# A change to a kernel

A Trainium2 kernel in raw Bass. Each change is traced through the code before it is run; then its result is given, and at the end why.

## The inputs

From the reference program:

~~~python
kernel_name = 'mk_lm_tower_d2_tok_ids256_r4_262116'
~~~

The reference program's inputs, by name, type and shape:

~~~text
x: int32 [16, 128]
L0_tok_emb: float32 [64, 128]
L0_tok_W_upd: float32 [128, 128]
L0_tok_b_upd: float32 [128]
L0_tok_W_f: float32 [128, 128]
L0_tok_b_f: float32 [128]
L0_tok_decay_param: float32 [1]
L0_tok_norm_g: float32 [128]
L0_tok_norm_b: float32 [128]
L0_tok_cms_ln_g: float32 [4, 128]
L0_tok_cms_ln_b: float32 [4, 128]
L0_tok_cms_W1: float32 [4, 128, 512]
L0_tok_cms_b1: float32 [4, 512]
L0_tok_cms_W2: float32 [4, 512, 128]
L0_tok_cms_b2: float32 [4, 128]
L0_tok_head_W: float32 [128, 64]
L0_tok_head_b: float32 [64]
L0_ffn_gate_w: float32 [64, 8]
L0_ffn_gate_b: float32 [8]
L0_ffn_w1: float32 [8, 64, 256]
L0_ffn_b1: float32 [8, 256]
L0_ffn_w2: float32 [8, 256, 64]
L0_ffn_b2: float32 [8, 64]
L1_attn_w_qkv: float32 [192, 64]
L1_attn_w_proj: float32 [64, 64]
L1_attn_b_proj: float32 [64]
L1_attn_rel_bias: float32 [127]
L1_ffn_router_w1: float32 [64, 32]
L1_ffn_router_b1: float32 [32]
L1_ffn_router_w2: float32 [32, 6]
L1_ffn_router_b2: float32 [6]
L1_ffn_expert_w1: float32 [6, 64, 64]
L1_ffn_expert_b1: float32 [6, 64]
L1_ffn_expert_w2: float32 [6, 64, 64]
L1_ffn_expert_b2: float32 [6, 64]
L1_ffn_expert_w3: float32 [6, 64, 64]
L1_ffn_expert_b3: float32 [6, 64]
~~~

## The kernel

This version passes the check below. Parts that the changes do not touch are left out, as marked.

~~~python
from contextlib import ExitStack
import numpy as np
import concourse.bass as bass
from concourse import mybir
F32 = mybir.dt.float32
F16 = mybir.dt.float16
I32 = mybir.dt.int32
U32 = mybir.dt.uint32
ALU = mybir.AluOpType
ACT = mybir.ActivationFunctionType
AX = mybir.AxisListType.X
P = 128
# ... lines 13 to 16 left out
class Ring:
    def __init__(self, banks, filled, freed):
        self.banks, self.filled, self.freed = banks, filled, freed
        self.at, self.readers = {}, []
    def add(self, key, reader):
        self.at[key] = len(self.readers)
        self.readers.append(reader)
    def bank(self, key):
        return self.banks[self.at[key] % len(self.banks)]
    def number(self, key):
        return self.at[key] + 1
    def wait_free(self, pe, key):
        before = self.at[key] - len(self.banks)
        if before >= 0:
            reader = self.readers[before]
            pe.wait_ge(self.freed[reader], self.readers[:before + 1].count(reader))
    def wait_read(self, eng, key):
        reader = self.readers[self.at[key]]
        eng.wait_ge(self.freed[reader], self.readers[:self.at[key] + 1].count(reader))
def build(nc, a, out):
    NB, S = a["x"].shape
    V, D = a["L0_tok_emb"].shape
    L, _, FF = a["L0_tok_cms_W1"].shape
    FC = FF // P
    _, E, W = None, *a["L0_ffn_gate_w"].shape[::-1]
    EF = a["L0_ffn_w1"].shape[2]
    EC = EF // P
    T = NB * S
    NT = T // P
    GT = 4
    NG = NT // GT
    GN = GT * P
# ... lines 49 to 54 stand in the diff
    HP = H1 // 2
    X, RH = a["L1_ffn_router_w1"].shape[0] and a["L1_ffn_expert_w1"].shape[0], a["L1_ffn_router_w1"].shape[1]
    XP = X // 2
    assert S == P and D == P and W == 64 and SLOTS % P == 0 and V == 64 and P == 2 * WS
    assert L == 4 and NG == 4
    STEP = [(0, 0), (0, 1), (0, 2), (0, 3), (1, 0), (1, 1), (1, 2), (2, 0), (2, 1), (1, 3), (3, 0), (3, 1),
# ... lines 61 to 115 stand in the diff
        def sem(name):
            return ctx.enter_context(nc.semaphore(name))
        ident = sb("ident", [P, P])
        ident16 = sb("ident16", [P, P], F16)
        tri = sb("tri", [P, P], F16)
        ones16 = sb("ones16", [P, P], F16)
        iota_v = sb("iota_v", [P, 1], I32)
        iota_vf = sb("iota_vf", [P, 1])
        not_zero = sb("not_zero", [V, 1])
        rank8 = sb("rank8", [P, E])
        rank6 = sb("rank6", [P, X])
# ... lines 127 to 134 stand in the diff
        relb = sb("relb", [P, WS])
        emb = sb("emb", [V, D])
        embf = sb("embf", [V, D])
        embT = sb("embT", [D, V])
# ... lines 139 to 154 left out
        NR = R_E1 + E * EC
        rows = sb("rows", [NR, P])
# ... lines 157 to 159 left out
        w1 = sb("w1", [D, L, FF])
# ... lines 161 to 193 left out
        stream = sb("stream", [P, 2, NT, D])
# ... lines 195 to 207 left out
        one = sb("one", [P, 1])
        neg_half = sb("neg_half", [P, GT])
        h = sb("h", [P, NT, W])
        ZB = 4
# ... lines 212 to 214 left out
        zs = sb("zs", [P, NT, RW], F16)
# ... lines 216 to 223 left out
        goh = sb("goh", [P, NT, E], F16)
        gex = sb("gex", [P, NT, E])
        gsum = sb("gsum", [P, NT])
        prob = sb("prob", [P, NT])
        pc = sb("pc", [P, NT, E])
        pos1 = sb("pos1", [P, NT])
        kept = sb("kept", [P, NT])
        base = sb("base", [P, NT])
# ... lines 232 to 238 stand in the diff
        w1p_flat = w1p[:, :, :, :].rearrange("p a l f -> p (a l f)").bitcast(F32)
        w2_flat = w2[:, :, :, :].rearrange("p l c d -> p (l c d)")
        hn_flat = hn[:, :, :].rearrange("p g n -> p (g n)")
# ... lines 242 to 248 stand in the diff
        yp = sb("yp", [P, GT, W])
        ya = sb("ya", [P, GT, W])
        yc = sb("yc", [P, GT, W])
# ... lines 252 to 275 left out
        shares = sb("shares", [P, 2, X, W])
# ... lines 277 to 293 left out
        wide = Ring(banks[0:4], sem("wide_filled"), {"act": sem("wide_freed_act"), "dve": sem("wide_freed_dve")})
        turn = Ring(banks[4:6], sem("turn_filled"), {"act": sem("turn_freed_act")})
        outp = Ring(banks[6:8], sem("outp_filled"), {"act": sem("outp_freed_act"), "dve": sem("outp_freed_dve")})
# ... lines 297 to 299 left out
        for what, n in PLAN:
# ... lines 301 to 324 left out
            if what == "head":
                outp.add(("head", n), "dve")
            if what == "score":
                wide.add(("s0", n), "act")
            if what == "context":
                outp.add(("ctx", n), "dve")
            if what == "gate":
                outp.add(("gate", n), "dve")
# ... lines 333 to 338 stand in the diff
            if e < E:
                wide.add(("em", e, 0), "act")
                wide.add(("em", e, 1), "dve")
            if e >= 1:
                outp.add(("ey", e - 1), "dve")
        for what, n in PLAN2:
            if what == "turn_a1":
# ... lines 346 to 371 left out
        LNS, NEXT, HT, ZT = [], [], [], []
        for what, n in PLAN:
# ... lines 374 to 389 left out
        for what, n in PLAN2:
# ... lines 391 to 407 left out
        in_emb, in_tok, in_rows, in_wf, in_norm = map(sem, ["in_emb", "in_tok", "in_rows", "in_wf", "in_norm"])
        in_w1 = [sem(f"in_w1_{i}") for i in range(L)]
        in_w2 = [sem(f"in_w2_{i}") for i in range(L)]
        in_b2, in_head, in_gate, in_exp, in_att, in_x1, in_xbd = map(
            sem, ["in_b2", "in_head", "in_gate", "in_exp", "in_att", "in_x1", "in_xbd"])
        zero_rows, scattered, ye_out, stored = map(sem, ["zero_rows", "scattered", "ye_out", "stored"])
        rows_back = [sem(f"rows_back_{k}") for k in range(XG)]
        gathered = [sem(f"gathered_{g}") for g in range(NG)]
        pool_step, ident_ready, const_ready, zeros_ready, xb_ready, rstd_ready, sd_ready, plo_ready, vlo_ready, parts_ready = map(
            sem, ["pool_step", "ident_ready", "const_ready", "zeros_ready", "xb_ready", "rstd_ready", "sd_ready",
                  "plo_ready", "vlo_ready", "parts_ready"])
# ... lines 419 to 426 stand in the diff
        act_step, keep_ready, hi_ready, tok16_ready, cols_ready, decay_exp, gex_ready, turned_w, vf_ready, pexp_ready, rh_ready, te_ready, tex_ready = map(
            sem, ["act_step", "keep_ready", "hi_ready", "tok16_ready", "cols_ready", "decay_exp", "gex_ready", "turned_w", "vf_ready",
                  "pexp_ready", "rh_ready", "te_ready", "tex_ready"])
# ... lines 430 to 437 left out
        def group(g):
            return slice(g * GT, (g + 1) * GT)
        block = ctx.enter_context(nc.Block())
        @block.sync
        def _(sp):
            sp.dma_start(tokens, row(a["x"].rearrange("b s -> (b s)"))).then_inc(in_tok, 16)
            sp.dma_start(emb[:, :], a["L0_tok_emb"]).then_inc(in_emb, 16)
            sp.dma_start(w_upd[:, :], a["L0_tok_W_upd"]).then_inc(in_emb, 16)
            sp.dma_start(b_upd[:, :], over_partitions(a["L0_tok_b_upd"], V)).then_inc(in_emb, 16)
            sp.dma_start(b_f[:, :], over_partitions(a["L0_tok_b_f"], V)).then_inc(in_emb, 16)
            sp.dma_start(w_f[:, :], a["L0_tok_W_f"]).then_inc(in_wf, 16)
            sp.dma_start(w1[:, 0, :], a["L0_tok_cms_W1"][0]).then_inc(in_w1[0], 16)
            sp.dma_start(w2[:, 0, :, :], a["L0_tok_cms_W2"][0].rearrange("(c p) d -> p c d", p=P)).then_inc(in_w2[0], 16)
            sp.dma_start(b2[:, :, :], over_partitions(a["L0_tok_cms_b2"])).then_inc(in_b2, 16)
            for i in range(1, L):
                sp.dma_start(w1[:, i, :], a["L0_tok_cms_W1"][i]).then_inc(in_w1[i], 16)
                sp.dma_start(w2[:, i, :, :], a["L0_tok_cms_W2"][i].rearrange("(c p) d -> p c d", p=P)).then_inc(in_w2[i], 16)
            sp.dma_start(head_w[:, :], a["L0_tok_head_W"]).then_inc(in_head, 16)
            sp.dma_start(head_b[:, :], over_partitions(a["L0_tok_head_b"])).then_inc(in_head, 16)
            sp.dma_start(gate_b[:, :], over_partitions(a["L0_ffn_gate_b"])).then_inc(in_gate, 16)
            sp.dma_start(r_b2[:, :], over_partitions(a["L1_ffn_router_b2"])).then_inc(in_gate, 16)
            sp.dma_start(qkv_rows[:, 0, :], a["L1_attn_w_qkv"][0:P, :]).then_inc(in_att, 16)
            sp.dma_start(qkv_rows[0:W, 1, :], a["L1_attn_w_qkv"][P:3 * W, :]).then_inc(in_att, 16)
            sp.dma_start(proj_rows[:, :], a["L1_attn_w_proj"]).then_inc(in_att, 16)
            rb = a["L1_attn_rel_bias"]
            sp.dma_start(relb_up[:, :], bass.AP(rb.tensor, rb.offset, [[1, WS], [1, WS]])).then_inc(in_att, 16)
            for i in range(2):
                half = slice(i * W, (i + 1) * W)
                sp.dma_start(wst[half, 0:C_E], a["L0_ffn_gate_w"]).then_inc(in_exp, 16)
                sp.dma_start(wst[half, C_E:C_Q].rearrange("d (e f) -> d e f", e=E), a["L0_ffn_w1"].rearrange("e d f -> d e f")).then_inc(in_exp, 16)
                sp.dma_start(wst[half, C_R:C_X], a["L1_ffn_router_w1"]).then_inc(in_x1, 16)
                sp.dma_start(wst[half, C_X:C_N].rearrange("d (e f) -> d e f", e=X), a["L1_ffn_expert_w1"].rearrange("e d f -> d e f")).then_inc(in_x1, 16)
                sp.dma_start(r_w2[i * RH:(i + 1) * RH, :], a["L1_ffn_router_w2"]).then_inc(in_x1, 16)
                sp.dma_start(bias_rows[32 * i:32 * i + 1, 0:W], row(a["L1_attn_b_proj"])).then_inc(in_x1, 16)
                sp.dma_start(bias_rows[32 * i:32 * i + 1, W:BN], row(a["L1_ffn_expert_b3"].rearrange("e w -> (e w)"))).then_inc(in_x1, 16)
            for e in range(E):
                sp.dma_start(e_w2[:, e, :, :], a["L0_ffn_w2"][e].rearrange("(c p) w -> p c w", p=P)).then_inc(in_exp, 16)
            sp.dma_start(e_b2[:, :, :], over_partitions(a["L0_ffn_b2"])).then_inc(in_exp, 16)
            sp.wait_ge(parts_ready, 3)
            for i in range(2):
                part = slice(i * W, (i + 1) * W)
                sp.dma_start(x_w2[part, :, part], a["L1_ffn_expert_w2"].rearrange("(q i) f g -> i f q g", i=2)[i]).then_inc(in_xbd, 16)
                sp.dma_start(x_w3[part, :, part], a["L1_ffn_expert_w3"].rearrange("(q i) f g -> i f q g", i=2)[i]).then_inc(in_xbd, 16)
            sp.wait_ge(scattered, 16 * NT)
# ... lines 482 to 490 stand in the diff
            sp.wait_ge(stored, 16 * NG)
        @block.gpsimd
        def _(pool):
            steps = [0]
            def link(ins):
                steps[0] += 1
                ins.then_inc(pool_step, 1)
                pool.wait_ge(pool_step, steps[0])
            def signal(ins, s, value):
                ins.then_inc(s, 1)
                pool.wait_ge(s, value)
            link(nc.gpsimd.memset(ident[:, :], 0.0))
            signal(nc.gpsimd.affine_select(out=ident[:, :], in_=ident[:, :], compare_op=ALU.not_equal, fill=1.0, base=0,
                                           pattern=[[-1, P]], channel_multiplier=1), ident_ready, 1)
            for i in range(2):
                link(nc.gpsimd.iota(iota_v[i * V:(i + 1) * V, :], pattern=[[0, 1]], base=0, channel_multiplier=1))
# ... lines 507 to 518 stand in the diff
                link(nc.gpsimd.affine_select(out=tri[:, :], in_=tri[:, :], compare_op=ALU.is_ge, fill=0.0, base=0,
# ... lines 520 to 527 stand in the diff
                link(nc.gpsimd.memset(headmask[:, :], 1.0 / WS16))
                for w in range(2):
                    part = headmask[w * W:(w + 1) * W, :]
                    link(nc.gpsimd.affine_select(out=part, in_=part, compare_op=ALU.is_ge, fill=0.0, base=0,
                                                 pattern=[[-HD, H1]], channel_multiplier=1))
                    link(nc.gpsimd.affine_select(out=part, in_=part, compare_op=ALU.is_ge, fill=0.0, base=HD - 1,
                                                 pattern=[[HD, H1]], channel_multiplier=-1))
# ... lines 535 to 542 left out
            def ln_root(key):
# ... lines 544 to 547 left out
                signal(nc.gpsimd.tensor_tensor(rstd[:, k % 2, :], ve[:, k % 2, :], neg_half[:, :], ALU.pow), rstd_ready, k + 1)
            def add_b2(n):
                i, g = STEP[n]
                k = NEXT.index(n)
                pool.wait_ge(x_ready, k + 1)
# ... lines 553 to 559 stand in the diff
                    ln_root(("c", AT[0, n - 2]))
                    add_b2(AT[0, n - 2])
                if what == "down" and STEP[n][0] + 1 < L:
                    m = AT[STEP[n][0] + 1, STEP[n][1]]
                    ln_root(("c", m))
                    add_b2(m)
                if what == "head":
                    ln_root(("a0", n))
                if what == "context":
                    ln_root(("f0", n))
                if what == "scatter":
                    pool.wait_ge(idx_ready, n + 1)
# ... lines 572 to 584 stand in the diff
                for i in range(2):
                    part = slice(i * WS, (i + 1) * WS)
                    at = slice(i * (HD + 1), i * (HD + 1) + HD)
                    signal(nc.gpsimd.tensor_tensor(vz[part, g % 2, 1, :, :, at], v5[part, :, :, i, :], vz[part, g % 2, 0, :, :, at], ALU.subtract),
                           vlo_ready, 2 * g + i + 1)
            def sub_max(t):
                pool.wait_ge(smx_ready, t + 1)
                if t >= 2:
                    pool.wait_ge(pexp_ready, t - 1)
                signal(nc.gpsimd.tensor_tensor(sd[:, t % 2, :, :], sm[:, t % 2, :, :], bc(smx[:, t % 2, :], WS), ALU.subtract), sd_ready, t + 1)
            def low_weights(t):
                pool.wait_ge(pexp_ready, t + 1)
                if t >= 2:
# ... lines 598 to 603 stand in the diff
                    low_values(n)
                if what == "scores":
                    sub_max(n)
                if what == "weights":
                    low_weights(n)
                if what == "project":
                    ln_root(("f1", n))
        @block.scalar
        def _(act):
            steps = [0]
            def link(ins):
                steps[0] += 1
                ins.then_inc(act_step, 1)
                act.wait_ge(act_step, steps[0])
            def copy(dst, src, scale=1.0):
                return nc.scalar.activation(dst, src, ACT.Copy, scale=scale)
# ... lines 620 to 632 left out
            for g in range(NG):
                c = slice(g * GN, (g + 1) * GN)
                copy(tokens16[:, c], tokens[:, c]).then_inc(tok16_ready, 1)
                if g == 0:
                    act.wait_ge(turn.filled, turn.number("emb"))
                    copy(embT[:, :], turn.bank("emb")[:, 0:V]).then_inc(turn.freed["act"], 1)
# ... lines 639 to 642 left out
            def keep(g):
                c = slice(g * GN, (g + 1) * GN)
                act.wait_ge(hot_ready, g + 1)
                nc.scalar.activation(keep_mem[:, c], wide.bank(("tok", g))[:, :], ACT.Relu, scale=-1.0, bias=one[:, 0:1]).then_inc(wide.freed["act"], 1)
                wide.wait_read(act, ("tok", g))
                nc.scalar.activation(keep_mem[:, c], keep_mem[:, c], ACT.Identity, scale=decay[:, 3:4], bias=decay[:, 2:3]).then_inc(keep_ready, 1)
            act.wait_ge(turn.filled, turn.number("rows"))
            copy(cols[:, :], turn.bank("rows")[:, 0:NR]).then_inc(turn.freed["act"], 1)
            turn.wait_read(act, "rows")
            def wait_hT(k):
                if k >= 2:
                    kind, n = HT[k - 2]
# ... lines 655 to 658 left out
            def zT_copy(key):
                i = ZT.index(key)
                act.wait_ge(turn.filled, turn.number(key))
                if i >= ZB:
                    kind, g = ZT[i - ZB]
                    ring, job = ZT_LAST[kind]
                    act.wait_ge(ring.filled, ring.number(job(g)))
                copy(zT[:, i % ZB, :], turn.bank(key)[:, 0:GN // 2].bitcast(F16)).then_inc(turn.freed["act"], 1)
            for what, n in PLAN:
                if what == "front" and n < NG:
                    keep(n)
                if what == "turn":
# ... lines 671 to 677 left out
                    nc.scalar.activation(hT[:, k % 2, :], b, ACT.Identity, bias=shift, scale=gain).then_inc(turn.freed["act"], 1)
                if what == "up":
                    i = STEP[n][0]
                    for c in range(FC):
# ... lines 682 to 684 left out
                        nc.scalar.activation(gT[:, n % 2, c, :], wide.bank(("h", n, c))[:, :], ACT.Gelu, scale=1.0 / WS16,
                                             bias=cols[:, R_B1 + i * FC + c:R_B1 + i * FC + c + 1]).then_inc(wide.freed["act"], 1)
                if what == "prep" and n == 4:
                    for key, at, m in (("qkv_w", C_Q, 3 * W), ("proj_w", C_P, W)):
                        act.wait_ge(turn.filled, turn.number(key))
                        copy(wst[0:W, at:at + m], turn.bank(key)[0:W, 0:m])
                        copy(wst[W:P, at:at + m], turn.bank(key)[0:W, 0:m]).then_inc(turn.freed["act"], 1)
                    act.wait_ge(outp.filled, outp.number("relb"))
                    copy(relb[:, :], outp.bank("relb")[:, 0:WS]).then_inc(outp.freed["act"], 1)
                if what == "xturn":
# ... lines 695 to 697 left out
                    copy(hT[:, k % 2, :], turn.bank(("xT", n))[:, :]).then_inc(turn.freed["act"], 1)
                if what == "zturn":
# ... lines 700 to 702 left out
                    copy(z0T[:, n % 2, :], turn.bank(("a0", n))[0:W, :]).then_inc(turn.freed["act"], 1)
                if what == "score":
                    act.wait_ge(wide.filled, wide.number(("s0", n)))
                    if n >= 2:
                        act.wait_ge(outp.filled, outp.number(("ctx", n - 2)))
                    nc.scalar.activation(ex[:, n % 2, :], wide.bank(("s0", n))[:, :], ACT.Exp, scale=float(W) ** -0.5).then_inc(wide.freed["act"], 1)
                if what == "fturn":
                    zT_copy(("f0", n))
# ... lines 711 to 720 stand in the diff
                nc.scalar.activation(hm[:, e % 2, 0, :], wide.bank(("em", e, 0))[:, 0:CAP], ACT.Relu,
                                     bias=e_b1s[:, e * EC:e * EC + 1]).then_inc(wide.freed["act"], 1)
            def qkv_copies(g):
                act.wait_ge(wide.filled, wide.number(("k", g)))
# ... lines 725 to 729 left out
                last.then_inc(wide.freed["act"], 1)
# ... lines 731 to 735 left out
                last.then_inc(wide.freed["act"], 1)
# ... lines 737 to 743 left out
                copy(vf[:, g % 2, :], outp.bank(("v", g))[:, :], 1.0 / WS16).then_inc(vf_ready, 1)
                act.wait_ge(vf_ready, g + 1)
                act.sem_inc(outp.freed["act"], 1)
# ... lines 747 to 754 left out
            def probs_turned(t):
# ... lines 756 to 758 left out
                copy(pT[:, t % 2, :, :, :].rearrange("p a h q -> p (a h q)"), turn.bank(("pT", t))[:, :].bitcast(F16)).then_inc(turn.freed["act"], 1)
# ... lines 760 to 802 left out
        def _(dve):
            steps = [0]
            v = nc.vector
            def link(ins):
                steps[0] += 1
                ins.then_inc(dve_step, 1)
                dve.wait_ge(dve_step, steps[0])
# ... lines 810 to 864 left out
            def memory(g):
                c = slice(g * GN, (g + 1) * GN)
                dve.wait_ge(wide.filled, wide.number(("u", g)))
                v.tensor_tensor_scan(mems[:, c], keep_mem[:, c], wide.bank(("u", g))[:, :], 0.0, ALU.mult, ALU.add).then_inc(wide.freed["dve"], 1)
            def first_norm(g):
# ... lines 870 to 876 left out
                last.then_inc(outp.freed["dve"], 1)
# ... lines 878 to 887 left out
            def w1_pair(i):
                dve.wait_ge(in_w1[i], 16)
                weight_pair(w1p[:, 0, i, :], w1p[:, 1, i, :], w1[:, i, :], WS16).then_inc(w1_ready, 1)
            def turn_pair(n):
                k = HT.index(("hT", n))
# ... lines 893 to 895 left out
            def front(s):
                if s < NG:
                    one_hot(s)
# ... lines 899 to 905 stand in the diff
            PIECES = [(i * C_Q // 4, (i + 1) * C_Q // 4) for i in range(4)] + [(C_Q, C_R), (C_R, C_N)]
            def prep(i):
                if i == 0:
                    dve.wait_ge(in_exp, 16 * (E + 5))
                    turn.wait_read(dve, "rows")
# ... lines 911 to 930 left out
            def down(n):
                i, g = STEP[n]
                dve.wait_ge(outp.filled, outp.number(("o", n)))
                dve.wait_ge(xb_ready, NEXT.index(n) + 1)
                v.tensor_tensor(x[:, group(g), :], outp.bank(("o", n))[:, :].rearrange("p (t d) -> p t d", t=GT), xb[:, group(g), :],
                                ALU.add).then_inc(x_ready, 1)
                dve.wait_ge(x_ready, NG + n + 1)
                dve.sem_inc(outp.freed["dve"], 1)
# ... lines 939 to 942 left out
            def head(g):
                dve.wait_ge(in_head, 32)
                dve.wait_ge(outp.filled, outp.number(("head", g)))
                link(v.tensor_tensor(h[:, group(g), :], outp.bank(("head", g))[:, 0:GT * W].rearrange("p (t w) -> p t w", t=GT),
                                     bm(head_b[:, :], GT), ALU.add))
                dve.sem_inc(outp.freed["dve"], 1)
                ln_stats(("a0", g), lambda j: h[:, g * GT + j, :])
                ln_norm(("a0", g), lambda j: h[:, g * GT + j, :], lambda j: z0[:, g * GT + j, 0:W]).then_inc(z0_ready, 1)
            def context(g):
# ... lines 952 to 958 left out
                dve.sem_inc(outp.freed["dve"], 1)
                ln_rows(("f0", g))
            def gate(g):
                t = group(g)
                dve.wait_ge(in_gate, 32)
                dve.wait_ge(outp.filled, outp.number(("gate", g)))
                lg = outp.bank(("gate", g))[:, 0:GT * E].rearrange("p (t e) -> p t e", t=GT)
                link(v.scalar_tensor_tensor(out=glog[:, t, :], in0=lg, scalar=1.0 / WS16, in1=bm(gate_b[:, :], GT), op0=ALU.mult, op1=ALU.add))
                dve.sem_inc(outp.freed["dve"], 1)
                link(v.tensor_reduce(gm[:, t], glog[:, t, :], AX, ALU.max))
                v.tensor_tensor(gd[:, t, :], glog[:, t, :], bc(gm[:, t], E), ALU.subtract).then_inc(gd_ready, 1)
                dve.wait_ge(gd_ready, g + 1)
                link(v.scalar_tensor_tensor(out=gv[:, t, :], in0=gd[:, t, :], scalar=0.0, in1=bm(rank8[:, :], GT), op0=ALU.is_equal, op1=ALU.mult))
                link(v.tensor_reduce(gbest[:, t], gv[:, t, :], AX, ALU.max))
                v.tensor_tensor(goh[:, t, :], bm(rank8[:, :], GT), bc(gbest[:, t], E), ALU.is_equal).then_inc(goh_ready, 1)
                link(v.tensor_scalar(base[:, t], gbest[:, t], -float(CAP), float(E * CAP - 1), ALU.mult, ALU.add))
                link(v.tensor_tensor(slot[:, t], base[:, t], trash[:, t], ALU.subtract))
            def place(g):
                t = group(g)
                dve.wait_ge(outp.filled, outp.number(("pos", g)))
                dve.wait_ge(goh_ready, g + 1)
# ... lines 980 to 985 stand in the diff
                v.tensor_tensor(idx_s[:, t], slot2[:, t], trash[:, t], ALU.add).then_inc(idx_ready, 1)
            for what, n in PLAN:
                if what == "front":
                    front(n)
                if what == "w1":
# ... lines 991 to 999 left out
                if what == "context":
                    context(n)
                if what == "gate":
                    gate(n)
                if what == "place":
                    place(n)
            for g in range(NG):
                t = group(g)
                dve.wait_ge(gex_ready, g + 1)
# ... lines 1009 to 1017 stand in the diff
                    dve.wait_ge(wide.filled, wide.number(("em", e, 1)))
                    if e >= 2:
                        dve.wait_ge(outp.filled, outp.number(("ey", e - 2)))
                    v.tensor_scalar(hm[:, e % 2, 1, :], wide.bank(("em", e, 1))[:, 0:CAP], e_b1s[:, e * EC + 1:e * EC + 2], 0.0,
                                    ALU.add, ALU.max).then_inc(wide.freed["dve"], 1)
                if e >= 1:
# ... lines 1024 to 1027 left out
                    if q % 2 == 0:
                        whole, part, pt, m0 = slice(t, t + 2), slice(0, R), t + 2, 0
                    else:
                        whole, part, pt, m0 = slice(t + 3, t + 5), slice(P - R, P), t + 2, 1
                    v.scalar_tensor_tensor(out=ye[part, pt, :], in0=y[part, 2 - 2 * m0, :], scalar=1.0 / WS16, in1=e_b2[part, q, :], op0=ALU.mult, op1=ALU.add)
                    v.scalar_tensor_tensor(out=ye[:, whole, :], in0=y[:, m0:m0 + 2, :], scalar=1.0 / WS16, in1=bm(e_b2[:, q, :], 2),
                                           op0=ALU.mult, op1=ALU.add).then_inc(ye_ready, 1)
                    dve.wait_ge(ye_ready, q + 1)
# ... lines 1036 to 1042 stand in the diff
                v.tensor_scalar(yfin[:, :, :], yn[:, :, :], 0.0, 0.0, ALU.mult, ALU.is_equal)
                link(v.tensor_scalar(yc[:, :, :], yn[:, :, :], CLIP, -CLIP, ALU.min, ALU.max))
                link(v.copy_predicated(yc[:, :, :], yfin[:, :, :], yn[:, :, :]))
                link(v.tensor_tensor(h[:, t, :], h[:, t, :], yc[:, :, :], ALU.add))
                ln_rows(("a1", g))
            def biased(t):
# ... lines 1049 to 1052 left out
                v.scalar_tensor_tensor(out=sm[:, t % 2, :, :], in0=s3, scalar=float(HD) ** -0.5, in1=bm(relb[:, :], H1),
                                       op0=ALU.mult, op1=ALU.add).then_inc(wide.freed["dve"], 1)
                wide.wait_read(dve, ("s1", t))
                v.tensor_reduce(smx[:, t % 2, :], sm[:, t % 2, :, :], AX, ALU.max).then_inc(smx_ready, 1)
            def heads_out(t):
# ... lines 1058 to 1069 left out
                last.then_inc(outp.freed["dve"], 1)
# ... lines 1071 to 1073 left out
            def projected(g):
# ... lines 1075 to 1077 left out
                dve.sem_inc(outp.freed["dve"], 1)
# ... lines 1079 to 1140 left out
        def _(pe):
# ... lines 1142 to 1148 left out
            def turns16(key, srcs):
                turn.wait_free(pe, key)
                bank = turn.bank(key)[:, :].bitcast(F16)
                for j, src in enumerate(srcs):
                    last = nc.tensor.transpose(bank[:, j * P:(j + 1) * P], src, ident16[:, :])
                last.then_inc(turn.filled, 1)
            def weights(a0, a1):
# ... lines 1156 to 1163 left out
            def front(s):
# ... lines 1165 to 1187 left out
            def up(n):
# ... lines 1189 to 1203 left out
            def down(n):
# ... lines 1205 to 1220 left out
            for what, n in PLAN:
# ... lines 1222 to 1238 left out
                if what == "xturn":
                    pe.wait_ge(x_ready, NG + AT[L - 1, n] + 1)
                    turns(("xT", n), [x[:, n * GT + j, :] for j in range(GT)], P)
                if what == "head":
                    pe.wait_ge(in_head, 32)
                    turn.wait_read(pe, ("xT", n))
                    outp.wait_free(pe, ("head", n))
# ... lines 1246 to 1249 left out
                if what == "zturn":
                    pe.wait_ge(z0_ready, n + 1)
# ... lines 1252 to 1267 left out
                if what == "gate":
                    pe.wait_ge(prep_ready, 1)
                    zt = z_turned(("f0", n))
                    outp.wait_free(pe, ("gate", n))
# ... lines 1272 to 1277 left out
                if what == "place":
                    g = n
                    pe.wait_ge(goh_ready, g + 1)
                    outp.wait_free(pe, ("pos", g))
                    cnt = outp.bank(("pos", g))[:, 0:GT * E].rearrange("p (t e) -> p t e", t=GT)
                    last = mm(cnt, tri[:, :], goh[:, group(g), :], stop=False)
                    for t in range(g * GT + GT - 1):
# ... lines 1285 to 1297 stand in the diff
                        at = C_E + e * EF + c * P
                        hi, lo = weights(at, at + P)
                        mm(b, hi, xeT[:, e * CAP:(e + 1) * CAP], stop=False)
                        mm(b, lo, xeT[:, e * CAP:(e + 1) * CAP], start=False).then_inc(wide.filled, 1)
# ... lines 1302 to 1311 left out
            def qkv(g):
# ... lines 1313 to 1431 left out
~~~

## The check

Each version is built for the chip and then run in the instruction-level simulator with its race detector on. The run must end, and the outputs must be finite and agree with the reference within bounds. A version can fail by a data race, a semaphore race, a deadlock, NaN or inf, wrong values, a read of memory that it has not written, or a refusal by the build. The simulator fills memory that was never written with NaN and refuses most reads of bytes that still belong to an earlier tile. The race detector takes semaphore waits and drains, with what follows from them, as order. Queue order serves between TensorE's matmuls and transposes, except in the row-tile case below; on another engine it does not order a compute instruction's write after an earlier compute instruction's read, whatever the distance. It also counts as data races, when nothing orders them, two engines on one PSUM bank and 32-partition quadrant, reads included; two matmuls from different row tiles of one tiling mode into one bank and quadrant; and two Pool instructions in which different Q7 cores both read or both write the same 16 partitions, the cores being counted from each operand's start partition. A wait on an engine's compute instruction covers its earlier compute instructions. Most reads of SBUF or PSUM bytes last written under another tensor's name are refused, padding included.

## Change 1, to the kernel above

~~~diff
--- before.py
+++ after.py
@@ -49,6 +49,7 @@
     CAP = -(-5 * T // (4 * E))
     SLOTS = E * CAP
     ST = SLOTS // P
+    EP = E // 2
     WS = 64
     H1 = 8
     HD = W // H1
@@ -61,55 +62,48 @@
             (2, 2), (2, 3), (3, 2), (3, 3)]
     NSTEP = len(STEP)
     AT = {lg: n for n, lg in enumerate(STEP)}
-    PLAN = [("front", 0), ("front", 1), ("w1", 0), ("front", 2), ("turn", 0), ("front", 3), ("up", 0), ("front", 4), ("turn", 1),
-            ("front", 5)]
-    EXTRA = {0: [("w1", 1)], 1: [("w1", 2)], 2: [("w1", 3)], 3: [("prep", 0)], 4: [("prep", 1)], 5: [("prep", 2)], 6: [("prep", 3)], 7: [("prep", 4)], 8: [("prep", 5)],
-             11: [("xturn", 0), ("head", 0)], 12: [("xturn", 1), ("head", 1), ("zturn", 0), ("score", 0)],
-             13: [("zturn", 1), ("context", 0), ("score", 1), ("fturn", 0), ("context", 1), ("gate", 0)],
-             14: [("fturn", 1), ("xturn", 2), ("place", 0), ("scatter", 0), ("gate", 1), ("head", 2)],
-             15: [("place", 1), ("scatter", 1), ("xturn", 3), ("head", 3), ("zturn", 2), ("score", 2), ("zturn", 3), ("score", 3), ("context", 2), ("context", 3),
-                  ("fturn", 2), ("gate", 2), ("fturn", 3), ("place", 2), ("scatter", 2), ("gate", 3), ("place", 3), ("scatter", 3)]}
+    EXTRA = {("w1", 1): 0.9, ("w1", 2): 1.9, ("w1", 3): 2.9,
+             ("prep", 0): 3.9, ("prep", 1): 4.9, ("prep", 2): 5.9, ("prep", 3): 6.9, ("prep", 4): 7.9, ("prep", 5): 8.9,
+             ("xturn", 0): 11.6, ("head", 0): 11.7, ("zturn", 0): 12.6, ("score", 0): 12.8, ("context", 0): 13.7, ("fturn", 0): 14.2,
+             ("gate", 0): 14.4, ("place", 0): 15.0, ("scatter", 0): 15.1,
+             ("xturn", 1): 12.6, ("head", 1): 12.7, ("zturn", 1): 13.6, ("score", 1): 13.8, ("context", 1): 14.6, ("fturn", 1): 14.9,
+             ("gate", 1): 15.2, ("place", 1): 15.7, ("scatter", 1): 15.8,
+             ("xturn", 2): 14.6, ("head", 2): 14.7, ("zturn", 2): 15.61, ("score", 2): 15.65, ("context", 2): 16.6, ("fturn", 2): 17.6,
+             ("gate", 2): 17.7, ("place", 2): 18.7, ("scatter", 2): 18.8,
+             ("xturn", 3): 15.9, ("head", 3): 16.0, ("zturn", 3): 17.0, ("score", 3): 17.1, ("context", 3): 18.0, ("fturn", 3): 19.0,
+             ("gate", 3): 19.1, ("place", 3): 20.0, ("scatter", 3): 20.1}
+    time = {("front", 0): -5.0, ("front", 1): -4.9, ("w1", 0): -4.8, ("front", 2): -4.7, ("front", 3): -3.0, ("front", 4): -1.0,
+            ("front", 5): 0.0, ("turn", 0): -4.0, ("turn", 1): -0.5, ("up", 0): -2.0}
     for n in range(NSTEP):
-        if n + 1 < NSTEP:
-            PLAN.append(("up", n + 1))
-        if n + 2 < NSTEP:
-            i, g = STEP[n + 2]
-            ahead = i == 0 or AT[i - 1, g] < n
-            PLAN += [("turn", n + 2), ("down", n)] if ahead else [("down", n), ("turn", n + 2)]
-        else:
-            PLAN.append(("down", n))
-        PLAN += EXTRA.get(n, [])
-    LAG_T, LAG_A, LAG_P = 3, 4, 2
-    PLAN2 = [("returned", 0), ("turn_a1", 0), ("returned", 1), ("turn_a1", 1), ("qkv", 0)]
-    experts_work = []
-    for s in range(NT + LAG_A + LAG_P + 1):
-        if s < NT:
-            PLAN2.append(("scores", s))
-        if s % GT == 1 and s // GT + 2 < NG:
-            PLAN2.append(("returned", s // GT + 2))
-        if 0 <= s - 1 < NT:
-            PLAN2.append(("weights", s - 1))
-        if 0 <= s - LAG_T < NT:
-            PLAN2.append(("turned", s - LAG_T))
-        if 0 <= s - LAG_A < NT:
-            PLAN2.append(("applied", s - LAG_A))
-        g = (s + 1) // GT
-        if (s + 1) % GT == 0 and 0 < g < NG:
-            PLAN2.append(("qkv", g))
-            if g + 1 < NG:
-                PLAN2.append(("turn_a1", g + 1))
-        PLAN2 += experts_work[:3]
-        experts_work = experts_work[3:]
-        t = s - LAG_A - LAG_P + 1
-        if t > 0 and t % GT == 0:
-            g = t // GT - 1
-            PLAN2.append(("project", g))
-            experts_work += [("rows", g), ("router", g)] + [("first", (g, q)) for q in range(XP)] + [("logits", g), ("second", (g, 0)), ("choice", g)]
-            experts_work += [("second", (g, q)) for q in range(1, XP)] + [("shares", g)] + [("third", (g, j)) for j in range(GT)]
-    PLAN2 += experts_work
-    RW = 2 * W + 2
+        if n >= 1:
+            time["up", n] = n - 0.9
+        time["down", n] = n + 0.5
+        if n >= 2:
+            i, g = STEP[n]
+            time["turn", n] = n - 2 + (0.3 if i == 0 or AT[i - 1, g] < n - 2 else 0.7)
+    time.update(EXTRA)
+    PLAN = sorted(time, key=time.get)
+    TILE_LAGS = {"scores": 0.0, "weights": 1.2, "turned": 3.3, "applied": 4.4}
+    GROUP_LAGS = {"returned": -6.9, "turn_a1": -4.5, "qkv": -0.9, "project": 9.5, "rows": 10.6, "router": 10.7, "logits": 11.8, "choice": 12.1, "shares": 12.8}
+    FIRST, FIRST_STEP, SECOND, SECOND_STEP, THIRD, THIRD_STEP = 10.71, 0.4, 12.0, 0.4, 13.6, 0.4
+    RETURNED_1, TURNED_1 = -5.0, -3.5
+    when = {("gather", g): -20.0 + g for g in range(NG)}
+    for t in range(NT):
+        for what, lag in TILE_LAGS.items():
+            when[what, t] = t + lag
+    for g in range(NG):
+        for what, lag in GROUP_LAGS.items():
+            when[what, g] = g * GT + lag
+        for q in range(XP):
+            when["first", (g, q)] = g * GT + FIRST + q * FIRST_STEP
+            when["second", (g, q)] = g * GT + SECOND + q * SECOND_STEP
+        for j in range(GT):
+            when["third", (g, j)] = g * GT + THIRD + j * THIRD_STEP
+    when["returned", 1], when["turn_a1", 1] = RETURNED_1, TURNED_1
+    PLAN2 = sorted(when, key=when.get)
+    RW = 2 * W
     xbuf = nc.dram_tensor("expert_rows", (SLOTS + T, RW), F16, kind="Internal").ap()
-    ybuf = nc.dram_tensor("token_rows", (T + SLOTS, W), F32, kind="Internal").ap()
+    ybuf = nc.dram_tensor("expert_outputs", (SLOTS, W), F32, kind="Internal").ap()
     with ExitStack() as ctx:
         def sb(name, shape, dt=F32):
             return ctx.enter_context(nc.sbuf_tensor(name, shape, dt))
@@ -127,8 +121,6 @@
         rank_i = sb("rank_i", [P, E], I32)
         trash_i = sb("trash_i", [P, NT], I32)
         trash = sb("trash", [P, NT])
-        number_i = sb("number_i", [P, NT], I32)
-        empty_i = sb("empty_i", [P, ST], I32)
         headmask = sb("headmask", [P, H1])
         flip = sb("flip", [WS, 2, WS])
         relb_up = sb("relb_up", [WS, WS])
@@ -232,7 +224,7 @@
         slot = sb("slot", [P, NT])
         slot2 = sb("slot2", [P, NT])
         idx_s = sb("idx_s", [P, NT], I32)
-        idx_b = sb("idx_b", [P, ST], I32)
+        idx_g = sb("idx_g", [P, NT], I32)
         pk = sb("pk", [P, NT])
         w1_flat = w1[:, :, :].rearrange("p l f -> p (l f)")
         stream_flat = stream[:, :, :, :].rearrange("p a t d -> p (a t d)")
@@ -242,7 +234,6 @@
         xe = w1_flat[:, 0:ST * RW // 2].bitcast(F16).rearrange("p (t w) -> p t w", t=ST)
         xeT = stream[:, 0, :, :].rearrange("p t d -> p (t d)")[:, 0:ST * P // 2].bitcast(F16)
         empty = stream[:, 0, :, :].rearrange("p t d -> p (t d)")[:, 0:ST * RW // 2]
-        zeros = stream[:, 1, :, :].rearrange("p t d -> p (t d)")[:, 0:NT * W]
         hm = sb("hm", [P, 2, EC, CAP])
         ye = w1p_flat[:, 0:ST * W].rearrange("p (t w) -> p t w", t=ST)
         yg = sb("yg", [P, NT, W])
@@ -333,6 +324,8 @@
             if what == "place":
                 outp.add(("pos", n), "dve")
         XG = ST // 4
+        def slots_end(e):
+            return min(XG, -(-(e + 1) * CAP // GN))
         for k in range(XG):
             turn.add(("xe", k), "act")
         for e in range(E + 1):
@@ -419,8 +412,8 @@
         dve_step, decay_ready, stats_ready, table_ready, etable_ready, hot_ready, w1_ready, x_ready, hn_ready, hp_ready, prep_ready = map(
             sem, ["dve_step", "decay_ready", "stats_ready", "table_ready", "etable_ready", "hot_ready", "w1_ready", "x_ready",
                   "hn_ready", "hp_ready", "prep_ready"])
-        z0_ready, zs_ready, goh_ready, gd_ready, idx_ready, ids_back, ye_ready, km_ready, smx_ready, o_ready = map(
-            sem, ["z0_ready", "zs_ready", "goh_ready", "gd_ready", "idx_ready", "ids_back", "ye_ready", "km_ready",
+        z0_ready, zs_ready, goh_ready, gd_ready, idx_ready, ye_ready, km_ready, smx_ready, o_ready = map(
+            sem, ["z0_ready", "zs_ready", "goh_ready", "gd_ready", "idx_ready", "ye_ready", "km_ready",
                   "smx_ready", "o_ready"])
         td_ready, tdl_ready, route_ready, rlo_ready, res_ready = map(
             sem, ["td_ready", "tdl_ready", "route_ready", "rlo_ready", "res_ready"])
@@ -482,9 +475,11 @@
             xr = xbuf[0:SLOTS, :].rearrange("(t p) w -> p t w", p=P)
             for k in range(XG):
                 sp.dma_start(xe[:, 4 * k:4 * k + 4, :], xr[:, 4 * k:4 * k + 4, :]).then_inc(rows_back[k], 16)
-            sp.wait_ge(ye_out, 16 * ST)
-            for g in range(NG):
-                sp.dma_start(yg[:, group(g), :], ybuf[g * GN:(g + 1) * GN, :].rearrange("(t p) w -> p t w", p=P)).then_inc(gathered[g], 16)
+            yr = ybuf.rearrange("(t p) w -> p t w", p=P)
+            for k in range(EP):
+                pair_tiles = slice(k * ST // EP, (k + 1) * ST // EP)
+                sp.wait_ge(ye_ready, 2 * k + 2)
+                sp.dma_start(yr[:, pair_tiles, :], ye[:, pair_tiles, :]).then_inc(ye_out, 16)
             for g in range(NG):
                 sp.wait_ge(res_ready, g + 1)
                 sp.dma_start(out.rearrange("b s w -> s b w")[:, group(g), :], res[:, group(g), :]).then_inc(stored, 16)
@@ -507,12 +502,8 @@
             signal(nc.gpsimd.memset(ones16[:, :], 1.0), const_ready, 1)
             signal(nc.gpsimd.memset(neg_half[:, :], -0.5), const_ready, 2)
             signal(nc.gpsimd.memset(one[:, :], 1.0), const_ready, 3)
-            link(nc.gpsimd.memset(empty, 0.0))
-            link(nc.gpsimd.iota(empty_i[:, :], pattern=[[1, ST]], base=T, channel_multiplier=ST))
-            link(nc.gpsimd.tensor_copy(empty.rearrange("p (t w) -> p t w", t=ST)[:, :, RW // 2 - 1], empty_i[:, :]))
-            signal(nc.gpsimd.memset(zeros, 0.0), zeros_ready, 1)
+            signal(nc.gpsimd.memset(empty, 0.0), zeros_ready, 1)
             nc.gpsimd.dma_start(xbuf[0:SLOTS, :].rearrange("(p k) w -> p (k w)", p=P), empty.bitcast(F16)).then_inc(zero_rows, 16)
-            nc.gpsimd.dma_start(ybuf[0:T, :].rearrange("(p k) w -> p (k w)", p=P), zeros).then_inc(zero_rows, 16)
             def more_constants():
                 link(nc.gpsimd.tensor_copy(ident16[:, :], ident[:, :]))
                 link(nc.gpsimd.memset(tri[:, :], 1.0))
@@ -520,8 +511,6 @@
                                              pattern=[[1, P]], channel_multiplier=-1))
                 link(nc.gpsimd.iota(rank_i[:, :], pattern=[[-1, E]], base=E, channel_multiplier=0))
                 link(nc.gpsimd.iota(trash_i[:, :], pattern=[[P, NT]], base=SLOTS, channel_multiplier=1))
-                link(nc.gpsimd.iota(number_i[:, :], pattern=[[P, NT]], base=0, channel_multiplier=1))
-                link(nc.gpsimd.tensor_copy(zs[:, :, :].bitcast(F32)[:, :, RW // 2 - 1], number_i[:, :]))
                 link(nc.gpsimd.memset(flip[:, :, :], 0.0))
                 link(nc.gpsimd.affine_select(out=flip[:, :, :], in_=flip[:, :, :], compare_op=ALU.not_equal, fill=1.0, base=1 - WS,
                                              pattern=[[0, 2], [1, WS]], channel_multiplier=1))
@@ -553,7 +542,7 @@
                 signal(nc.gpsimd.tensor_tensor(xb[:, group(g), :], x[:, group(g), :], bm(b2[:, i, :], GT), ALU.add), xb_ready, k + 1)
             more_constants()
             pool.wait_ge(in_b2, 16)
-            pool.wait_ge(zero_rows, 32)
+            pool.wait_ge(zero_rows, 16)
             for what, n in PLAN:
                 if what == "front" and n >= 2:
                     ln_root(("y", n - 2))
@@ -572,13 +561,11 @@
                     for t in range(n * GT, (n + 1) * GT):
                         nc.gpsimd.indirect_dma_start(out=xbuf[:, :], out_offset=bass.IndirectOffsetOnAxis(ap=idx_s[:, t:t + 1], axis=0),
                                                      in_=zs[:, t, :], in_offset=None).then_inc(scattered, 16)
-            for e in range(E):
-                pool.wait_ge(ye_ready, e + 1)
-                for t in ([0, 1] if e % 2 == 0 else [2, 3, 4]):
-                    t += 5 * (e // 2)
-                    pool.wait_ge(ids_back, t // 4 + 1)
-                    nc.gpsimd.indirect_dma_start(out=ybuf[:, :], out_offset=bass.IndirectOffsetOnAxis(ap=idx_b[:, t:t + 1], axis=0),
-                                                 in_=ye[:, t, :], in_offset=None).then_inc(ye_out, 16)
+            def gather(g):
+                pool.wait_ge(ye_out, 16 * EP)
+                for t in range(g * GT, (g + 1) * GT):
+                    nc.gpsimd.indirect_dma_start(out=yg[:, t, :], out_offset=None, in_=ybuf[:, :],
+                                                 in_offset=bass.IndirectOffsetOnAxis(ap=idx_g[:, t:t + 1], axis=0)).then_inc(gathered[g], 16)
             def low_values(g):
                 pool.wait_ge(vf_ready, g + 1)
                 v5 = vf[:, g % 2, :].rearrange("p (t h i d) -> p t h i d", t=2 * GT, h=HP, i=2)
@@ -598,6 +585,8 @@
                     pool.wait_ge(turn.filled, turn.number(("pT", t - 2)))
                 signal(nc.gpsimd.tensor_tensor(pp[:, t % 2, 1, :], pf[:, t % 2, :], pp[:, t % 2, 0, :], ALU.subtract), plo_ready, t + 1)
             for what, n in PLAN2:
+                if what == "gather":
+                    gather(n)
                 if what == "returned":
                     ln_root(("a1", n))
                 if what == "qkv":
@@ -711,10 +700,13 @@
             for g in range(NG):
                 act.wait_ge(gd_ready, g + 1)
                 nc.scalar.activation(gex[:, group(g), :], gd[:, group(g), :], ACT.Exp).then_inc(gex_ready, 1)
-            for k in range(XG):
+            def slots_turned(k):
                 act.wait_ge(turn.filled, turn.number(("xe", k)))
-                copy(xeT[:, k * 512:(k + 1) * 512], turn.bank(("xe", k))[:, 0:GN // 2].bitcast(F16)).then_inc(turn.freed["act"], 1)
+                copy(xeT[:, k * GN:(k + 1) * GN], turn.bank(("xe", k))[:, 0:GN // 2].bitcast(F16)).then_inc(turn.freed["act"], 1)
+            slots_turned(0)
             for e in range(E):
+                for k in range(slots_end(e), slots_end(e + 1)):
+                    slots_turned(k)
                 act.wait_ge(wide.filled, wide.number(("em", e, 0)))
                 if e >= 2:
                     act.wait_ge(outp.filled, outp.number(("ey", e - 2)))
@@ -899,7 +891,7 @@
                 if 1 <= s <= NG:
                     memory(s - 1)
                 if s == 2:
-                    dve.wait_ge(zero_rows, 32)
+                    dve.wait_ge(zero_rows, 16)
                     dve.wait_ge(in_norm, 32)
                 if s >= 2:
                     first_norm(s - 2)
@@ -980,6 +972,7 @@
                 link(v.tensor_tensor(pc[:, t, :], outp.bank(("pos", g))[:, 0:GT * E].rearrange("p (t e) -> p t e", t=GT), goh[:, t, :], ALU.mult))
                 dve.sem_inc(outp.freed["dve"], 1)
                 link(v.tensor_reduce(pos1[:, t], pc[:, t, :], AX, ALU.add))
+                v.scalar_tensor_tensor(out=idx_g[:, t], in0=pos1[:, t], scalar=float(CAP), in1=base[:, t], op0=ALU.min, op1=ALU.add)
                 v.tensor_scalar(kept[:, t], pos1[:, t], float(CAP), None, ALU.is_le)
                 link(v.tensor_tensor(slot2[:, t], slot[:, t], pos1[:, t], ALU.add))
                 link(v.tensor_tensor(slot2[:, t], slot2[:, t], kept[:, t], ALU.mult))
@@ -1009,9 +1002,6 @@
                 link(v.tensor_reduce(gsum[:, t], gex[:, t, :], AX, ALU.add))
                 link(v.reciprocal(prob[:, t], gsum[:, t]))
                 link(v.tensor_tensor(pk[:, t], prob[:, t], kept[:, t], ALU.mult))
-            for k in range(XG):
-                dve.wait_ge(rows_back[k], 16)
-                v.tensor_copy(idx_b[:, 4 * k:4 * k + 4], xe[:, 4 * k:4 * k + 4, :].bitcast(F32)[:, :, RW // 2 - 1]).then_inc(ids_back, 1)
             R = CAP - 2 * P
             for e in range(E + 1):
                 if e < E:
@@ -1036,7 +1026,7 @@
                     dve.sem_inc(outp.freed["dve"], 1)
             def returned(g):
                 t = group(g)
-                dve.wait_ge(gathered[g], 16)
+                dve.wait_ge(gathered[g], 16 * GT)
                 link(v.tensor_tensor(yp[:, :, :], yg[:, t, :], bc(pk[:, t], W), ALU.mult))
                 link(v.tensor_scalar(ya[:, :, :], yp[:, :, :], 0.0, None, ALU.max))
                 link(v.scalar_tensor_tensor(out=yn[:, :, :], in0=yp[:, :, :], scalar=0.0, in1=ya[:, :, :], op0=ALU.min, op1=ALU.add))
@@ -1285,13 +1275,16 @@
                         j = max(0, t - g * GT + 1)
                         last = mm(cnt[:, j:GT, :], ones16[:, :], bm(goh[:, t, :], GT - j), start=False, stop=(t == g * GT + GT - 2))
                     last.then_inc(outp.filled, 1)
-            for k in range(XG):
+            def turn_slots(k):
                 pe.wait_ge(rows_back[k], 16)
-                turns16(("xe", k), [xe[:, 4 * k + j, 0:2 * W] for j in range(4)])
-            turn.wait_read(pe, ("xe", XG - 1))
+                turns16(("xe", k), [xe[:, 4 * k + j, :] for j in range(4)])
+            turn_slots(0)
             pe.wait_ge(prep_ready, 4)
             for e in range(E + 1):
                 if e < E:
+                    for k in range(slots_end(e), slots_end(e + 1)):
+                        turn_slots(k)
+                    turn.wait_read(pe, ("xe", slots_end(e) - 1))
                     for c in range(EC):
                         wide.wait_free(pe, ("em", e, c))
                         b = wide.bank(("em", e, c))[:, 0:CAP]
~~~

### Trace

1. The hunks in order.
- `EP = E // 2`: new constant.
- PLAN and PLAN2 become lists sorted by time; PLAN2 gains `gather`; `RW` drops to `2 * W`; `ybuf` becomes (SLOTS, W).
- `number_i`, `empty_i`, `zeros`, `idx_b`, `ids_back` go; `idx_g` and `slots_end` come.
- Sync: plain stores `ye` to `ybuf` in expert pairs, on `ye_ready`, `ye_out`.
- Pool: one zeroing DMA, `zero_rows` 32 to 16 (also on DVE); the scatter into `ybuf` becomes `gather(g)` on `gathered[g]`.
- ACT and PE: the `xe` turns interleave with the experts.
- DVE: writes `idx_g` in `place`; `returned` waits `16 * GT`.

2. Numbers. NT = 16, T = 2048. The old scatter tiles `t += 5 * (e // 2)` give 5 tiles a pair, so 2·CAP = 640, CAP = 320; 5·2048/(4E) = 320 gives E = 8. SLOTS = 2560, ST = 20, XG = 5, EP = 4, GN = 512, RW = 128, R = 64.

3. `slots_end(e)` = min(5, ceil((e+1)·320/512)): 1, 2, 2, 3, 4, 4, 5, 5, 5 for e = 0..8. Turn 0 comes first, then turn 1 at e = 0, turn 2 at e = 2, turn 3 at e = 3, turn 4 at e = 5; each once. Expert e needs columns up to (e+1)·320: e = 1 needs 640, waits key 1 (1024); e = 3 needs 1280, key 2 (1536); e = 7 needs 2560, key 4. `turn.wait_read(pe, ("xe", slots_end(e) - 1))` covers every read of `xeT`.

4. Can the interleave lock? PE: turn 0, turn 1, em 0, em 1, ey 0, turn 2. ACT: copy 0, copy 1, hm 0, hm 1, copy 2, hm 2. Turn 2 needs copy 0, turn 3 copy 1, turn 4 (e = 5) copy 2, all earlier on ACT. Copy k waits on a turn that PE issues before em of the same e. Consecutive turns use different banks of `banks[4:6]`, reuse guarded by `wait_free`. No cycle forms.

5. The stores. k = 0..3 take tiles 0:5, 5:10, 10:15, 15:20. Expert 0 writes tiles 0, 1 and partitions 0:64 of tile 2; expert 1 writes partitions 64:128 of tile 2 and tiles 3, 4. `sp.wait_ge(ye_ready, 2 * k + 2)` follows both experts, and the increment sits on the later of each expert's two writes. Row (t p) = 128t + p is the slot number, as in `xr`. All 2560 rows are written. `pool.wait_ge(ye_out, 16 * EP)` = 64 is the full count of four DMAs, so no partial sum meets it.

6. `idx_g`. With `rank8` = E − e, `base` = e·320 − 1, `pos1` ≥ 1. A kept token gets `slot2 + trash` = base + pos1 for the scatter and min(pos1, 320) + base for the gather: the same row. A dropped token gets row e·320 + 319 ≤ 2559, written and finite, and `pk` = 0 nulls it. The int32 output from a DVE op holds values below 2^24, exact by the Trainium skill's "VectorE: DVE Perf Modes". Its inputs `pos1` and `base` follow `link` waits. Pool reads it after `pool.wait_ge(idx_ready, n + 1)`, an increment on a later DVE instruction, which covers the write. Its neighbours `kept` and `slot2` write other tensors.

7. `gathered[g]`: four indirect DMAs, wait 64, the full count. Gathers sort at −20..−17, ahead of `ln_root(("a1", 0))`, and depend only on `ye_out`, which needs nothing further from Pool.

8. Removed waits. `ids_back` ordered only `idx_b`. `zero_rows` now has one DMA, both waits read 16. `empty` spans 1280 words of `stream[:, 0]`, zeroed, `zeros_ready` still waited through `signal`. `xbuf` is zeroed before the scatter by the Pool wait. `zs` at width 128 loses only the number column. `xe[..., :]` equals the old `0:2 * W`.

9. PLAN core. Sorted: front 0, front 1, w1 0, front 2, turn 0, front 3, up 0, front 4, turn 1, front 5, up 1 (0.1), then turn n+2 and down n at n+0.3 or n+0.7 around n+0.5, then w1 or prep at n+0.9. That reproduces the old list. For n = 13, STEP (2,3), AT[1,3] = 9 < 11: turn at 11.3. For n = 14, AT[2,2] = 12, not < 12: turn at 12.7, after down 12.

10. PLAN extras. AT[3, g] = 10, 11, 14, 15, so xturn must follow downs at 10.5, 11.5, 14.5, 15.5; it stands at 11.6, 12.6, 14.6, 15.9. Ties: zturn 0 before xturn 1 at 12.6; turn 14 before head 1 at 12.7 (earlier insertion); turn 15 before context 0 at 13.7; context 1 before xturn 2 at 14.6. Each group's chain rises in time, and each kind is in group order, so counted waits such as `gd_ready`, `goh_ready`, `idx_ready` match. Place g needs `goh` of earlier groups: gates at 14.4, 15.2, 17.7, 19.1 precede places at 15.0, 15.7, 18.7, 20.0.

11. Two-slot buffers. `ex[n % 2]`: score 2 (15.65) waits ctx 0 (13.7); score 3 (17.1) waits ctx 1 (14.6). `z0T[n % 2]`: zturn 2 at 15.61 follows score 0 and context 0; zturn 3 at 17.0 follows context 1. `hT`: order turn 13, xturn 0, xturn 1, turn 14, turn 15, xturn 2, xturn 3. Turn 14 reuses the slot of xturn 0, read by head 0 (11.7); turn 15 (13.7) that of xturn 1, read by head 1 (12.7); xturn 2 that of turn 14, read by DVE's `turn_pair` (12.7); xturn 3 that of turn 15, `turn_pair` (13.7). Every reader comes earlier. `ve`/`rstd` slots go by `LNS`, built from the plan in lines left out.

12. PLAN2 against the old loop. Start: returned 0, returned 1, turn_a1 0, turn_a1 1, returned 2 not until 1.1, qkv 0 at −0.9. Returned 1 now precedes turn_a1 0; `yp`, `ya`, `yc` are reused under links. Tiles: scores 2, weights 1 (2.2), scores 3, weights 2, turned 0 (3.3): `sub_max(t)` waits weights t−2, `low_weights(2)` waits pT 0, which PE reaches without Pool's later work. qkv g at 4g−0.9 and project g at 4g+9.5 match the old steps. turn_a1 2 (3.5) and 3 (7.5) follow returned 2 (1.1) and 3 (5.1).

13. Expert chain, XP = 3. For g = 0: rows 10.6, router 10.7, first 10.71, 11.11, 11.51, logits 11.8, second 12.0, choice 12.1, second 12.4, then second 2 at 12.0 + 0.8 ties with shares at 12.8. Does shares sort first? `when` takes GROUP_LAGS before `second`, and 12.0 + 2·0.4 rounds to the same double as 12.8, so shares precedes second (g,2), reversing the old order. The shares step computes the routing weights, which follow choice (12.1); third starts at 13.6, after both. The handlers for these are left out. Third (0, 1..3) at 14.0..14.8 overlaps project 1 (13.5), rows 1 (14.6), first (1,0) (14.71); the old plan ended third 0 before rows 1. The guards for those buffers are in lines left out.

14. Weighing. The printed lines show no unordered access, no partial semaphore count and no unwritten read. The riskiest new access is the gather from `ybuf` by `idx_g`, closed by `pool.wait_ge(ye_out, 16 * EP)` and the clamp to CAP. The remaining risk lies in the two reorderings of step 13, decided in unprinted lines. The forecast is a pass.

Verdict before the run: it passes the check (chance of passing: 66 in 100).

### Result

The version failed with a data race.

~~~text
RaceCondition: Serialization hazard (Pool instruction with Q7 core 4 reading SBUF partitions 64-79 then Pool instruction with Q7 core 0 reading SBUF partitions 64-79): the earlier instruction completes at semaphore $139 >= 64 and engine Pool has only waited for $139 >= 0 when the current instruction issues; two Q7 cores both reading, or both writing, the same 16 SBUF partitions at the same time can corrupt data and hang the Pool engine (seen on trn2 hardware). Make the Pool engine wait for the earlier instruction's completion before it issues the current one.
Earlier instruction:
I-469 :  PL DMACopy out=[dt.float32@yg_set+704:[[1024, 128], [1, 64]]] in=[dt.float32@expert_outputs_set:[[64, 2560], [1, 64]], dt.int32@idx_g_set+11:[[16, 128], [1, 1]], R[Pool_last_index_467]] queue=qPoolDynamic mode=Copy oob_is_err=True cce_op=AluOpType.bypass single_packet=False ant_dge_precooked=False  update:S[gathered_2]+=16
Current instruction:
I-496 :  PL TensorTensor wait:S[vlo_ready]>=1 out=[dt.float16@vz_set+148041:[[2304, 64], [18, 32], [1, 8]]] in=[dt.float32@onehot_set+65544:[[1024, 64], [16, 32], [1, 8]], dt.float16@vz_set+147465:[[2304, 64], [18, 32], [1, 8]]] op=AluOpType.subtract  update:S[vlo_ready]++1
~~~

## Trying a fix

The message pairs two Pool reads of partitions 64-79. I-469 is the gather of tile 11 (idx_g+11, yg+704 = 11 * 64), last of group 2; it reads idx_g from partition 0, so core 4 has 64-79. I-496 is low_values(0) with i = 1: its operands start at partition 64 (65544 = 64 * 1024 + 8), so core 0 has them. The change issues all gathers at -20 to -17. Before qkv 0 at -0.9 only returned 0 and 1 stand, so Pool's ln_root likely covers gathered[0] and gathered[1]; returned 2 comes at 1.1. Nothing waits for gathered[2] to reach 64, and gathered[3] has the same gap. The vlo_ready wait orders only the first half. Pool needs all gathers complete before its first shifted read; waits at low_values(0) supply that and leave the early issue alone.

~~~diff
--- before.py
+++ after.py
@@ -568,4 +568,7 @@
                                                  in_offset=bass.IndirectOffsetOnAxis(ap=idx_g[:, t:t + 1], axis=0)).then_inc(gathered[g], 16)
             def low_values(g):
+                if g == 0:
+                    for k in range(NG):
+                        pool.wait_ge(gathered[k], 16 * GT)
                 pool.wait_ge(vf_ready, g + 1)
                 v5 = vf[:, g % 2, :].rearrange("p (t h i d) -> p t h i d", t=2 * GT, h=HP, i=2)
~~~

Each gathered semaphore gets four DMAs of 16, so 64 is its full count, and every gather is issued before low_values(0) in Pool's order. The gathers need only ye_out, so the waits close no cycle. Other printed Pool work between them starts at partition 0. No buffer or other count changes. The remaining risk is a second fault later in PLAN2, chiefly the reordered shares and second work, whose handlers are left out; a pass is likelier. Chance of passing: 77 in 100.

The patched version passed the check.

The run confirms that ordering the gathers before `low_values(0)` closes the race, with no second fault; it was not run on a chip. The patch cures the fault, and it also gives up the overlap of late gathers with the i = 0 half of `low_values(0)`, which was safe; waits before the i = 1 half would also do and would keep that overlap. That `ln_root` covers `gathered[0]` and `gathered[1]` is a guess at left-out lines. "Nothing waits for gathered[2] to reach 64" is too wide: DVE's `returned(2)` does, later.

## Why change 1 failed

The deciding rule comes from the check: two Pool instructions in which different Q7 cores both read, or both write, the same 16 partitions need a completion wait or an explicit drain between them on Pool. Before the change, `sp.wait_ge(ye_out, 16 * ST)` preceded the `yg` loads, so every Pool scatter had finished before `returned` and, likely through `ln_root`, before any `low_values`. The message says that such a pair can corrupt data and hang the Pool engine, as seen on trn2.

The trace in hindsight. Step 7 is true as far as it goes but stopped short: the gathers "depend only on `ye_out`, which needs nothing further from Pool." It checked what the gathers wait for, not which Pool instructions follow while they are in flight.

Step 8 omitted the removed `sp.wait_ge(ye_out, 16 * ST)`. No step visited `low_values`, where `part = slice(i * WS, (i + 1) * WS)` starts at partition 64 for i = 1. Step 12 recorded "returned 2 not until 1.1, qkv 0 at −0.9" without drawing the consequence. Step 14's "no unordered access" is therefore false, and so is its claim that the remaining risk lies in the two reorderings of step 13.

Step 12 also says that the qkv times "match the old steps". The step is the same, but not the order within it: 4g−0.9 now sorts ahead of that step's `weights`, `turned` and `applied`, where there are any, which it used to follow. This order and the step 13 reorderings stand in the patched version too, so the check does not object to them.

To carry over. When Pool-issued indirect DMAs are added, or the wait that closed earlier ones is removed, find every later Pool instruction that puts a different Q7 core on the same 16 partitions, both reading or both writing, as when its operand starts at another partition than the DMA's. Confirm that a wait chain reaching Pool, or an explicit drain on Pool, before that instruction covers the full completion count of each such DMA that it conflicts with.
